# A change to a kernel

A Trainium2 kernel in raw Bass. Each change is traced through the code before it is run; then its result is given, and at the end why.

## The inputs

From the reference program:

~~~python
kernel_name = 'mk_gnn_resnorm_d2_gnn_r32_3a46ba'
~~~

The reference program's inputs, by name, type and shape:

~~~text
x: float32 [50000, 160]
src: int32 [25000]
dst: int32 [25000]
edge_attr_16: float32 [25000, 16]
edge_attr_4: float32 [25000, 4]
edge_attr_64: float32 [25000, 64]
node_vec1: float32 [50000, 1]
L0_gnn_lin1_ws: float32 [64, 64]
L0_gnn_lin1_wv: float32 [32, 32]
L0_gnn_fc_w1: float32 [64, 64]
L0_gnn_fc_w2: float32 [64, 224]
L0_gnn_sc_ws: float32 [64, 96]
L0_gnn_sc_wv: float32 [32, 32]
L0_gnn_lin2_ws: float32 [96, 96]
L0_gnn_lin2_wv: float32 [128, 32]
L1_gnn_Wfc1: float32 [16, 64]
L1_gnn_Wfc2: float32 [64, 192]
L1_gnn_Wsc0: float32 [64, 64]
L1_gnn_Wsc1: float32 [32, 32]
L1_gnn_Wl1_0: float32 [64, 64]
L1_gnn_Wl1_1: float32 [32, 32]
L1_gnn_Wl2_s: float32 [96, 64]
L1_gnn_Wl2_v: float32 [96, 32]
L1_gnn_Wa: float32 [96, 1]
~~~

## The kernel

This version passes the check below. Parts that the changes do not touch are left out, as marked.

~~~python
import math
import numpy as np
import concourse.bass as bass
from concourse import mybir
from contextlib import ExitStack
F32 = mybir.dt.float32
I32 = mybir.dt.int32
ALU = mybir.AluOpType
ACT = mybir.ActivationFunctionType
P = 128
N, E = 50000, 25000
S, V = 64, 32
D = S + 3 * V
M = S + 2 * V
PAIR = 2 * P
NP = -(-E // PAIR)
T = 4
GROUP = T * P
NG = -(-N // GROUP)
N_PAD = NG * GROUP
ROWS = N_PAD + PAIR
H = 64
EPS = 1e-5
WARM = 6
CHUNK = 2048
SHIFT = 11
NCLEAR = -(-N_PAD // CHUNK)
FLY = 2
BOUND = 16
EARLY = 15
LAYERS = [
    dict(R=64, W=224, SO=96, SG=96, ROW=192, cross=True),
    dict(R=16, W=192, SO=65, SG=64, ROW=162, cross=False),
]
PACK = [("fc1_0", 2 * H), ("fc1_1", 2 * H), ("fc2_0", 224), ("fc2_1", 384),
        ("lin1_m0", M), ("lin1_m1", M), ("lin1_z0", 2 * V), ("lin1_z1", 2 * V),
        ("mapA0", 128), ("mapA1", 97), ("mapB0", 96), ("mapB1", 96), ("mapC", 96),
        ("self_m0", 160), ("self_m1", 128), ("self_z0", 128), ("self_z1", 128)]
PLACE, at_ = {}, 0
for name_, cols_ in PACK:
    PLACE[name_] = slice(at_, at_ + cols_)
    at_ += cols_
PACKED = at_
def wait_count(eng, sem, n):
    if not isinstance(n, int) or n > 0:
        eng.wait_ge(sem, n)
def run_stages(eng, base, count, depth, stages, unroll=4):
    assert (count - depth) % unroll == 0
    for k in range(base, base + depth):
        for lag, f in stages:
            if k - lag >= base:
                f(k - lag, k - lag - base, (k - lag) % unroll)
    with eng.Fori(base + depth, base + count - unroll + 1, unroll) as i:
        for r in range(unroll):
            for lag, f in stages:
                f(i + (r - lag), i + (r - lag - base), (base + depth + r - lag) % unroll)
    for k in range(base + count, base + count + depth):
        for lag, f in stages:
            if k - lag < base + count:
                f(k - lag, k - lag - base, (k - lag) % unroll)
def first_of(u, ring):
    return NG + (u - NG) % ring
def landed(j, turn, ring, per=16):
    return (j - turn) * (per // ring) + per
def stored(n, turn, per=16):
    return per * len(range(turn, n, 4))
RING = 8
SHARED = 7
def shared(m):
    return isinstance(m, int) and m >= NG - SHARED
def program(nc, A, out):
    ctx = ExitStack()
    with ctx:
        def sb(name, shape, dt=F32):
            return ctx.enter_context(nc.sbuf_tensor(name, shape, dt))
        def two(name, shape, dt=F32):
            return [sb(f"{name}{u}", shape, dt) for u in range(2)] * (RING // 2)
        def four(name, shape, dt=F32):
            return [sb(f"{name}{u}", shape, dt) for u in range(4)] * (RING // 4)
        def eight(name, shape, dt=F32):
            return [sb(f"{name}{u}", shape, dt) for u in range(RING)]
        def sem(name):
            return ctx.enter_context(nc.semaphore(name))
        def sem4(name):
            return [sem(f"{name}{u}") for u in range(4)] * (RING // 4)
        def dram(name, shape):
            return nc.dram_tensor(name, shape, F32, kind="Internal").ap()
        x1_rows = dram("x1_rows", (N_PAD, D))
        base_rows = dram("base_rows", (N_PAD, D))
        table = [dram(f"table{l}", (ROWS, LAYERS[l]["ROW"])) for l in range(2)]
        ident = sb("ident", [P, P])
        weights = sb("weights", [P, PACKED])
        def packed(name, rows=P):
            return weights[0:rows, PLACE[name]]
        fc1 = [packed("fc1_0"), packed("fc1_1")]
        fc2 = [packed(f"fc2_{l}") for l in range(2)]
        lin1_m = [packed(f"lin1_m{l}") for l in range(2)]
        lin1_z = [packed(f"lin1_z{l}") for l in range(2)]
        mapA = [packed(f"mapA{l}") for l in range(2)]
        mapB = [packed(f"mapB{l}") for l in range(2)]
        mapC = packed("mapC", 3 * V)
        self_m = [packed(f"self_m{l}") for l in range(2)]
        self_z = [packed(f"self_z{l}") for l in range(2)]
        zeros = sb("zeros", [P, 16 * 192])
        earlier = sb("earlier", [P, PAIR])
        spare_row = sb("spare_row", [P, NP, 2])
        spare_i = sb("spare_i", [P, NP, 2], I32)
        minus_half = sb("minus_half", [P, 2 * T])
        dst_all = sb("dst_all", [P, NP * 2], I32)
        attr_all = sb("attr_all", [P, NP * 2, 6])
        ea_all = sb("ea_all", [P, NP * 2, 6])
        row_all = sb("row_all", [P, NP * 2], I32)
        dst_f = sb("dst_f", [P, NP * 2])
        to_spare = sb("to_spare", [P, NP * 2])
        a_all = sb("a_all", [P, NG, T])
        half_a = sb("half_a", [P, NG, T])
# ... lines 117 to 168 left out
        ps = ctx.enter_context(nc.psum_tensor("ps", [P, 8 * 512], F32))
        def bank(b, n=512):
            return ps[:, b * 512:b * 512 + n]
# ... lines 172 to 179 left out
        def rows_of(b, n):
            return ps[:, b * 512:(b + 2) * 512].rearrange("p (t c) -> p t c", t=T)[:, :, 0:n]
# ... lines 182 to 285 left out
        for l in range(2):
            SG = LAYERS[l]["SG"]
# ... lines 288 to 290 left out
        def planes(ap):
            return ap.rearrange("p t (i c) -> p t i c", c=V)
        block = ctx.enter_context(nc.Block())
        @block.sync
        def _(sp):
# ... lines 296 to 301 left out
            for l in range(2):
                base = l * NP
                def load_attr(j, m, u, early=False):
                    if l == 0 and isinstance(m, int) and m < EARLY and not early:
                        return
                    wait_count(sp, s_hid, j - 7)
                    R2 = 2 * LAYERS[l]["R"]
                    sp.dma_start(attrT[u][0:R2, :], A[f"attrT{l}"][bass.ds(m, 1)].rearrange("a k e -> k (a e)")).then_inc(s_attr[u], 16)
                def load_dst_row(j, m, u, early=False):
                    if l == 0 and isinstance(m, int) and m < EARLY and not early:
                        return
                    wait_count(sp, s_same, j - 7)
                    sp.dma_start(dst_row[u][:, :], A["dst_row"][bass.ds(m, 1), :].partition_broadcast(P)).then_inc(s_drow[u], 16)
                def clear_chunk(k):
                    n = min(CHUNK, N_PAD - k * CHUNK)
                    sp.dma_start(table[0][k * CHUNK:k * CHUNK + n, :].rearrange("(p r) c -> p (r c)", p=P),
                                 zeros[:, 0:n // P * LAYERS[0]["ROW"]]).then_inc(s_zero0[k % 4], 16)
                def clear_table0():
# ... lines 320 to 322 left out
                    for k in range(NCLEAR):
# ... lines 324 to 326 left out
                        clear_chunk(k)
                        if k >= 4 and k % 2 == 0 and 8 + (k - 4) // 2 < EARLY:
                            j = 8 + (k - 4) // 2
                            load_attr(j, j, j % RING, early=True)
# ... lines 331 to 334 left out
                def clear_table1(j, m, u):
                    if not (isinstance(m, int) and m >= NP - 8):
                        sp.wait_ge(s_scat[u % 4], landed(j, u % 4, 4, 32))
                    sp.dma_start(table[1][bass.ds(m * GROUP, GROUP), :].rearrange("(p t) c -> p (t c)", t=T),
                                 zeros[:, 0:T * LAYERS[1]["ROW"]]).then_inc(s_zero1, 16)
                def load_x1(g, m, u):
                    wait_count(sp, s_bstore[u], landed(g - RING, first_of(u, RING), RING))
                    sp.sem_inc(s_sptick, 1)
                    sp.dma_start(x1g[u][:, :, :].rearrange("p t c -> p (t c)"),
                                 x1_rows[bass.ds(m * GROUP, GROUP), :].rearrange("(p t) c -> p (t c)", t=T)).then_inc(s_x1[u], 32)
                def store_base(g, m, u):
                    sp.wait_ge(s_z1, 2 * (g + 1 - NG))
                    sp.dma_start(base_rows[bass.ds(m * GROUP, GROUP), :].rearrange("(p t) c -> p (t c)", t=T),
                                 x1g[u][:, :, :].rearrange("p t c -> p (t c)")).then_inc(s_bstore[u], 16)
                def pair_landed(j, m, u):
                    sp.wait_ge(s_scat[u % 4], landed(j, u % 4, 4, 32))
                    sp.sem_inc(s_sptick, 1)
                assert NP == NG
                if l == 0:
                    clear_table0()
                else:
                    sp.wait_ge(s_attr0, 1)
                    for u in range(4):
                        sp.wait_ge(s_store[u], stored(NG, u))
                if l == 0:
                    run_stages(sp, base, NP, 18, [(0, load_attr), (0, load_dst_row), (8, clear_table1)], RING)
                else:
                    run_stages(sp, base, NP, 10, [(10, pair_landed), (4, store_base), (0, load_x1),
                                                  (0, load_attr), (0, load_dst_row)], RING)
                W = LAYERS[l]["ROW"]
                def load_turned(g, m, u):
                    wait_count(sp, s_xb, g - 7)
                    sp.dma_start(xzT[u][:, :], A["xzT"][bass.ds(m, 1)].rearrange("a k n -> k (a n)")).then_inc(s_nxT[u], 16)
                def load_base(g, m, u):
                    wait_count(sp, s_res, g - 7)
                    sp.sem_inc(s_sptick, 1)
                    sp.dma_start(x1g[u][:, :, :].rearrange("p t c -> p (t c)"),
                                 base_rows[bass.ds(m * GROUP, GROUP), :].rearrange("(p t) c -> p (t c)", t=T)).then_inc(s_base[u], 16)
                def load_table(g, m, u):
                    if isinstance(m, int) and m == 0:
                        for v in range(4):
                            sp.wait_ge(s_scat[v], stored((l + 1) * NP, v, 32))
                    if l == 0:
                        wait_count(sp, s_f, g - 7)
                        sp.sem_inc(s_sptick, 1)
                    wait_count(sp, s_res if l else s_fhalf, g - 7)
                    sp.sem_inc(s_sptick, 1)
                    sp.dma_start(tab2[u // 2][:, u % 2, 0:T * W],
                                 table[l][bass.ds(m * GROUP, GROUP), :].rearrange("(p t) c -> p (t c)", t=T)).then_inc(s_nx[u], 16)
                def store_last():
                    to = x1_rows if l == 0 else out
                    for m in range(NG - SHARED, NG):
                        u = (l * NG + m) % RING
                        sp.wait_ge(s_y, l * NG + m + 1)
                        sp.wait_ge(s_yrest, SHARED * l + m - (NG - SHARED) + 1)
                        sp.dma_start(to[m * GROUP:(m + 1) * GROUP, :].rearrange("(p t) c -> p (t c)", t=T),
                                     y[u][:, :, :].rearrange("p t c -> p (t c)")).then_inc(s_store[u], 16)
                if l == 0:
                    run_stages(sp, 0, NG, 10, [(0, load_turned), (1, load_table)], RING)
                    store_last()
                    sp.dma_start(table[1][N_PAD:ROWS, :].rearrange("(p t) c -> p (t c)", p=P),
                                 zeros[:, 0:2 * LAYERS[1]["ROW"]]).then_inc(s_zero1, 16)
                else:
                    for u in range(RING):
                        sp.wait_ge(s_bstore[u], landed(2 * NG - RING + (u - 2 * NG) % RING, first_of(u, RING), RING))
                    run_stages(sp, NG, NG, 10, [(0, load_base), (2, load_table)], RING)
                    store_last()
            for u in range(4):
                sp.wait_ge(s_store[u], stored(2 * NG, u))
        @block.gpsimd
        def _(pool):
# ... lines 406 to 408 left out
            nc.gpsimd.memset(minus_and_two[:, :, :], 2.0)
            nc.gpsimd.iota(spare_i[:, :, :], pattern=[[0, NP], [P, 2]], base=N_PAD, channel_multiplier=1).then_inc(s_step, 1)
            pool.wait_ge(s_step, 1)
            nc.gpsimd.affine_select(out=ident[:, :], in_=ident[:, :], compare_op=ALU.not_equal, fill=1.0,
                                    base=0, pattern=[[-1, P]], channel_multiplier=1)
            nc.gpsimd.affine_select(out=earlier[:, P:PAIR], in_=earlier[:, P:PAIR], compare_op=ALU.is_gt, fill=0.0,
                                    base=0, pattern=[[-1, P]], channel_multiplier=1)
            nc.gpsimd.tensor_copy(spare_row[:, :, :], spare_i[:, :, :]).then_inc(s_pconst, 1)
            for l in range(2):
                rows, width = (A["x_rows"], D + 1) if l == 0 else (x1_rows, D)
                def gather(j):
                    wait_count(pool, s_xgT, j - RING + 1)
                    if l == 0:
                        wait_count(pool, s_ea, j - RING + 1)
                    for t in range(2):
                        at = (j - l * NP) * 2 + t
                        pool.indirect_dma_start(
                            out=xg[j % RING][:, t, 0:width], out_offset=None, in_=rows,
                            in_offset=bass.IndirectOffsetOnAxis(ap=src_all[:, at:at + 1], axis=0)).then_inc(s_gather[j % RING], 16)
                def scatter(j):
                    pool.wait_ge(s_sumsb, j + 1)
# ... lines 430 to 433 left out
                    if j == 0:
                        pool.wait_ge(s_zspare, 16)
                    if l == 0 and j < BOUND:
                        pool.wait_ge(s_cleared, need[j])
                    if l == 0 and j == BOUND:
                        pool.wait_ge(s_cleared, NCLEAR)
                    if j == NP:
                        pool.wait_ge(s_zero1, 16 * (NG + 1))
                    W = LAYERS[l]["ROW"]
                    for t in range(2):
                        at = (j - l * NP) * 2 + t
                        pool.indirect_dma_start(
                            out=table[l], out_offset=bass.IndirectOffsetOnAxis(ap=row_all[:, at:at + 1], axis=0),
                            in_=sums[j % 4][:, t, 0:W], in_offset=None, compute_op=ALU.add).then_inc(s_scat[j % 4], 16)
                if l == 0:
                    pool.wait_ge(s_src, 16)
                else:
                    for u in range(4):
                        pool.wait_ge(s_store[u], stored(NG, u))
# ... lines 453 to 461 left out
                def powers(g, m, u):
# ... lines 463 to 472 left out
                    ts(var_in[:, :], both[:, :, 1], 4.0 / D, 4.0 * EPS, ALU.mult, ALU.add).then_inc(s_p2, 2)
                    ts(minus_and_two[:, 0, :], both[:, :, 0], -1.0, None, ALU.mult)
                    pool.wait_ge(s_p2, g + 1)
                    tt(var4[:, :], var_in[:, :], apart2[:, :], ALU.add).then_inc(s_p3, 2)
# ... lines 477 to 481 left out
                def factor(g, m, u):
                    if u % 2 == 0:
                        return
                    tt = nc.gpsimd.tensor_tensor
                    h = u // 2
                    q = small2[h]
                    pool.wait_ge(s_q2, g + 1 - NG)
                    tt(q[:, 1, :, :], a_all[:, bass.ds(m - 1, 2), :], q[:, 1, :, :], ALU.mult).then_inc(s_q3, 2)
                    pool.wait_ge(s_q3, g + 1 - NG)
                    tt(q[:, 2, :, :], q[:, 1, :, :], tab1_2[h][:, :, :, 0], ALU.mult).then_inc(s_q4, 2)
                    pool.wait_ge(s_q4, g + 1 - NG)
                    tt(q[:, 3, :, :], q[:, 2, :, :], q[:, 1, :, :], ALU.mult).then_inc(s_q5, 2)
                def tanh_argument(g, m, u):
                    wait_count(pool, s_fhalf, g - 3)
                    pool.sem_inc(s_ptick, 1)
                    pool.wait_ge(s_added, g + 1)
                    pool.sem_inc(s_ptick, 1)
                    half = half_a[:, bass.ds(m, 1), :].rearrange("p g t -> p (g t)").unsqueeze(2).to_broadcast([P, T, V])
                    nc.gpsimd.tensor_tensor(gate[u][:, :, :], tab[u][:, :, S:96], half, ALU.mult).then_inc(s_arg, 1)
                def gated_half(g, m, u):
                    pool.wait_ge(s_scgate, g + 1)
                    pool.sem_inc(s_ptick, 1)
                    wait_count(pool, s_y, g - 7)
                    b = slice(T // 2, T)
                    nc.gpsimd.tensor_tensor(planes(res[u][:, b, S:D]), planes(tab[u][:, b, 96:192]),
                                            gate[u][:, b, :].unsqueeze(2).to_broadcast([P, T // 2, 3, V]), ALU.mult).then_inc(s_fhalf, 1)
                if l == 0:
                    run_stages(pool, 0, NG, 18, [(3, gated_half), (0, tanh_argument), (6, powers)], RING)
                else:
                    run_stages(pool, NG, NG, 10, [(0, factor), (5, powers)], RING)
        @block.tensor
        def _(pe):
# ... lines 514 to 518 left out
            for l in range(2):
                L = LAYERS[l]
                SO, R2 = L["SO"], 2 * L["R"]
                def turn_x(j, m, u):
                    pe.wait_ge(s_gather[u], landed(j, u, RING, 32))
                    pe.wait_ge(s_xz, j + 1)
                    wait_count(pe, s_xgTsb, j)
                    for t in range(2):
                        turn(xgT_ps[:, t, :], xg[u][:, t, 0:M], ident[:, :])
                    turn(xgT_ps[0:2 * V, 2, :], xz[u][:, :, :], ident[:, :]).then_inc(s_xgT, 1)
                def hidden(j, m, u):
                    pe.wait_ge(s_attr[u], landed(j, u, RING))
                    wait_count(pe, s_hidsb, j)
                    mm(hidT_ps, fc1[l][:, :], attrT[u][:, :], start=True, stop=True).then_inc(s_hid, 1)
                def first_map(j, m, u):
                    pe.wait_ge(s_xgTsb, j + 1)
                    wait_count(pe, s_hs, j)
                    pe.wait_ge(s_hidsb, j + 1)
                    for t in range(2):
                        mm(h_ps[:, t, 0:M], xgT[u][:, t, :], lin1_m[l][:, :], start=True, stop=True)
                    mm(h_ps[:, :, M:D], xgT[u][:, 2, :], lin1_z[l][:, :], start=True, stop=True).then_inc(s_h, 1)
                def edge_weights(j, m, u):
                    wait_count(pe, s_mid, j)
                    if l == 0:
                        for t in range(2):
                            q = slice(t * H, (t + 1) * H)
                            last = mm(w_ps[0][:, t, :], hidT[u][q, :], fc2[0][q, :], start=True, stop=True)
                    else:
                        last = mm(w_ps[1].rearrange("p t c -> p (t c)"), hidT[u][:, :], fc2[1][:, :], start=True, stop=True)
                    last.then_inc(s_wd, 1)
                def turn_mid(j, m, u):
                    pe.wait_ge(s_mid, j + 1)
                    wait_count(pe, s_midTsb, j)
                    for c in range(2):
                        for t in range(2):
                            last = turn(midT_ps[:, 2 * c + t, :], mid[u][:, t, c * P:(c + 1) * P], ident[:, :])
                    if L["cross"]:
                        for t in range(2):
                            last = turn(midT_ps[0:96, 4 + t, :], mid[u][:, t, 256:352], ident[:, :])
                    last.then_inc(s_midT, 1)
                def second_map(j, m, u):
                    pe.wait_ge(s_midTsb, j + 1)
                    wait_count(pe, s_ms, j)
                    wait_count(pe, s_mv, j)
                    for t in range(2):
                        mm(o_ps[l][:, t, 0:SO + V], midT[u][:, t, :], mapA[l][:, :], start=t == 0, stop=not L["cross"],
                           skip_group_check=True)
                        last = mm(o_ps[l][:, t, SO + V:SO + 4 * V], midT[u][:, 2 + t, :], mapB[l][:, :], start=False,
                                  stop=not L["cross"], skip_group_check=True)
                        if L["cross"]:
                            last = mm(o_ps[l][:, t, SO:SO + 3 * V], midT[u][0:96, 4 + t, :], mapC[:, :], start=False,
                                      stop=True, skip_group_check=True)
                    last.then_inc(s_o, 1)
                def sum_pair(j, m, u):
                    pe.wait_ge(s_ms, j + 1)
                    pe.wait_ge(s_mv, j + 1)
                    pe.wait_ge(s_same, j + 1)
                    wait_count(pe, s_sumsb, j)
                    if isinstance(j, int) and j == 0:
                        pe.wait_ge(s_need1, 1)
                    mm(sum_ps[l][:, 0, :], same0[u][:, :], msg[l][u][:, 0, :], start=True, stop=False)
                    mm(sum_ps[l][:, 0, :], same1[u][:, 0:P], msg[l][u][:, 1, :], start=False, stop=True)
                    mm(sum_ps[l][:, 1, :], same1[u][:, P:PAIR], msg[l][u][:, 1, :], start=True, stop=True).then_inc(s_sum, 1)
                def turn1(g, b, u):
                    pe.wait_ge(s_x1[u], landed(g, first_of(u, RING), RING, 32))
                    pe.wait_ge(s_x1z, g + 1 - NG)
                    wait_count(pe, s_nTsb, 2 * (g - NG) + b)
                    for t in range(2):
                        last = turn(x1T_ps[:, t * P:(t + 1) * P], x1g[u][:, 2 * b + t, 0:M], ident[:, :])
                    if b == 0:
                        last = turn(z1T_ps, x1z[u][:, :, :], ident[:, :])
                    last.then_inc(s_nT, 1)
                def nodes1(g, b, u):
                    v = u % 4
                    pe.wait_ge(s_nTsb, 2 * (g - NG) + b + 1)
                    wait_count(pe, s_z1, 2 * (g - NG) + b)
                    for t in range(2):
                        q = slice((2 * b + t) * P, (2 * b + t + 1) * P)
                        mm(n1_ps[:, t, 0:M], xT[v][:, q], self_m[1][:, :], start=True, stop=True)
                    mm(n1_ps[:, :, M:D], z1T[v][:, :], self_z[1][:, b * 2 * V:(b + 1) * 2 * V], start=True, stop=True).then_inc(s_n1, 1)
                def turn1a(g, m, u):
                    turn1(g, 0, u)
                def turn1b(g, m, u):
                    turn1(g, 1, u)
                def nodes1a(g, m, u):
                    nodes1(g, 0, u)
                def nodes1b(g, m, u):
                    nodes1(g, 1, u)
                if l == 1:
                    pe.wait_ge(s_added, NG)
                    for _ in range(2 * WARM):
                        mm(ps[:, 0:512], ident[:, :], zeros[:, 0:512], start=True, stop=True)
                    pe.wait_ge(s_res, NG)
                if l == 0:
                    run_stages(pe, 0, NP, 10, [(1, first_map), (0, hidden), (1, edge_weights), (0, turn_x),
                                               (3, second_map), (2, turn_mid), (5, sum_pair)], RING)
                else:
                    run_stages(pe, NP, NP, 10, [(1, first_map), (0, hidden), (1, edge_weights), (2, nodes1a), (0, turn_x),
                                                (1, turn1a), (3, second_map), (2, turn_mid), (1, turn1b),
                                                (2, nodes1b), (5, sum_pair)], RING)
                def nodes0(g, m, u):
                    pe.wait_ge(s_nxT[u], landed(g, u, RING))
                    wait_count(pe, s_added, g - 1)
                    o = n0_ps[u]
                    for t in range(T):
                        mm(o[:, t, 0:160], xT[u][:, t * P:(t + 1) * P], self_m[0][:, :], start=True, stop=True)
                    for b in range(2):
                        last = mm(o[:, 2 * b:2 * b + 2, 160:192], zT[u][:, :], self_z[0][:, b * 2 * V:(b + 1) * 2 * V],
                                  start=True, stop=True)
                    last.then_inc(s_np, 1)
                def turn_back(g, m, u):
                    wait_count(pe, s_res, g - 1)
                    for t in range(T):
                        turn(x0_ps[u][:, t, 0:M], xT[u][:, t * P:(t + 1) * P], ident[:, :])
                    for b in range(2):
                        q = slice(b * 2 * V, (b + 1) * 2 * V)
                        last = turn(x0_ps[u][:, 2 * b:2 * b + 2, M:D], zT[u][q, :], ident[q, q])
                    last.then_inc(s_xb, 1)
                if l == 0:
                    pe.wait_ge(s_sumsb, NP)
                    for _ in range(WARM):
                        mm(ps[:, 0:512], ident[:, :], zeros[:, 0:512], start=True, stop=True)
                    run_stages(pe, 0, NG, 10, [(0, nodes0), (3, turn_back)], RING)
        @block.scalar
        def _(act):
            copy = nc.scalar.copy
            for u in range(RING):
                act.dma_start(attrT[u][0:2 * LAYERS[0]["R"], :],
                              A["attrT0"][u:u + 1].rearrange("a k e -> k (a e)")).then_inc(s_attr[u], 16)
                act.dma_start(dst_row[u][:, :], A["dst_row"][u:u + 1, :].partition_broadcast(P)).then_inc(s_drow[u], 16)
            for l in range(2):
                L = LAYERS[l]
                SO, W = L["SO"], L["ROW"]
                def copy_h(j, m, u):
                    act.wait_ge(s_h, j + 1)
                    if not (isinstance(j, int) and j == (l + 1) * NP - 1):
                        act.wait_ge(s_hid, j + 2)
                    wait_count(act, s_mid, j - 1)
                    copy(hs[u][:, :, 0:D], h_ps[:, :, :])
                    copy(hs[u][:, :, D:D + 2 * V], h_ps[:, :, S:S + 2 * V]).then_inc(s_hs, 1)
                def hidden_act(j, m, u):
                    act.wait_ge(s_hid, j + 1)
                    wait_count(act, s_wd, j - 1)
                    nc.scalar.activation(hidT[u][:, :], hidT_ps, ACT.Silu).then_inc(s_hidsb, 1)
                def copy_z(j, m, u):
                    act.wait_ge(s_gather[u], landed(j, u, RING, 32))
                    wait_count(act, s_xgT, j - 1)
                    copy(xz[u][:, :, :], xg[u][:, :, M:D]).then_inc(s_xz, 1)
                def copy_xT(j, m, u):
                    act.wait_ge(s_xgT, j + 1)
                    wait_count(act, s_h, j - 1)
                    copy(xgT[u][:, 0:2, :], xgT_ps[:, 0:2, :])
                    copy(xgT[u][0:2 * V, 2, :], xgT_ps[0:2 * V, 2, :]).then_inc(s_xgTsb, 1)
                def copy_message(j, m, u):
                    act.wait_ge(s_o, j + 1)
                    wait_count(act, s_sum, j - 1)
                    copy(msg[l][u][:, :, 0:SO], o_ps[l][:, :, 0:SO]).then_inc(s_ms, 1)
                def copy_midT(j, m, u):
                    act.wait_ge(s_midT, j + 1)
                    wait_count(act, s_o, j - 1)
                    last = copy(midT[u][:, 0:4, :], midT_ps[:, 0:4, :])
                    if L["cross"]:
                        last = copy(midT[u][0:96, 4:6, :], midT_ps[0:96, 4:6, :])
                    last.then_inc(s_midTsb, 1)
                def copy_sums(j, m, u):
                    act.wait_ge(s_sum, j + 1)
                    wait_count(act, s_scat[u % 4], landed(j - 4, u % 4, 4, 32))
                    copy(sums[u][:, :, 0:W], sum_ps[l][:, :, :]).then_inc(s_sumsb, 1)
                def copy_z1(g, m, u):
                    act.wait_ge(s_x1[u], landed(g, first_of(u, RING), RING, 32))
                    wait_count(act, s_nT, 2 * (g - 1 - NG))
                    copy(x1z[u][:, :, :], x1g[u][:, :, M:D]).then_inc(s_x1z, 1)
                def copy_nT(g, b, u):
                    v = u % 4
                    act.wait_ge(s_nT, 2 * (g - NG) + b + 1)
                    wait_count(act, s_n1, 2 * (g - NG - 3) + b)
                    last = copy(xT[v][:, 2 * b * P:2 * (b + 1) * P], x1T_ps)
                    if b == 0:
                        last = copy(z1T[v][:, :], z1T_ps)
                    last.then_inc(s_nTsb, 1)
                def copy_nTa(g, m, u):
                    copy_nT(g, 0, u)
                def copy_nTb(g, m, u):
                    copy_nT(g, 1, u)
                if l == 0:
                    run_stages(act, 0, NP, 10, [(0, copy_z), (1, copy_h), (0, hidden_act), (0, copy_xT),
                                                (3, copy_message), (2, copy_midT), (5, copy_sums)], RING)
                else:
                    run_stages(act, NP, NP, 10, [(0, copy_z), (1, copy_h), (0, hidden_act), (0, copy_xT),
                                                 (1, copy_nTa), (3, copy_message), (2, copy_midT), (0, copy_z1),
                                                 (1, copy_nTb), (5, copy_sums)], RING)
                def gates(g, m, u):
                    act.wait_ge(s_added, g + 1)
                    wait_count(act, s_y, g - 7)
                    for t in range(T):
                        a = a_all[:, bass.ds(m, 1), t:t + 1].rearrange("p g t -> p (g t)")
                        last = nc.scalar.activation(res[u][:, t, 0:S], tab[u][:, t, 0:S], ACT.Silu, scale=a)
                    last.then_inc(s_silu, 1)
                    act.wait_ge(s_arg, g + 1)
                    nc.scalar.activation(gate[u][:, :, :], gate[u][:, :, :], ACT.Tanh).then_inc(s_gate, 1)
                def normalise(g, m, u):
                    act.wait_ge(s_shift, g + 1)
                    wait_count(act, s_store[u], landed(g - 4, u % 4, 4))
                    for t in range(T // 2 if shared(m) else T):
                        last = nc.scalar.activation(y[u][:, t, :], res[u][:, t, :], ACT.Identity,
                                                    scale=rstd[u][:, t:t + 1], bias=shift[u][:, t:t + 1])
                    last.then_inc(s_y, 1)
                def store(g, m, u):
                    if shared(m):
                        return
                    act.wait_ge(s_y, g + 1)
                    act.sem_inc(s_atick, 1)
                    to = x1_rows if l == 0 else out
                    act.dma_start(to[bass.ds(m * GROUP, GROUP), :].rearrange("(p t) c -> p (t c)", t=T),
                                  y[u][:, :, :].rearrange("p t c -> p (t c)")).then_inc(s_store[u], 16)
                run_stages(act, l * NG, NG, 10 if l else 18, ([(8, normalise), (9, store), (0, gates)] if l == 0 else [(9, store), (8, normalise)]), RING)
        @block.vector
        def _(dve):
            tt, stt = nc.vector.tensor_tensor, nc.vector.scalar_tensor_tensor
            nc.vector.memset(zeros[:, :], 0.0).then_inc(s_fill, 1)
            for u in range(2):
                nc.vector.memset(xgT[u][:, :, :], 0.0)
                nc.vector.memset(msg[1][u][:, :, 161:162], 1.0)
            dve.wait_ge(s_w, 16)
            for w, f in scales:
                last = nc.vector.tensor_scalar(w, w, f, None, ALU.mult)
            last.then_inc(s_scaled, 1)
            dve.wait_ge(s_all, 48)
            dve.wait_ge(s_pconst, 1)
            nc.vector.tensor_scalar(half_a[:, :, :], a_all[:, :, :], 0.5, None, ALU.mult).then_inc(s_half, 1)
            nc.vector.tensor_copy(dst_f[:, :], dst_all[:, :]).then_inc(s_dstf, 1)
            dve.wait_ge(s_dstf, 1)
            tt(to_spare[:, :], spare_row[:, :, :].rearrange("p j t -> p (j t)"), dst_f[:, :], ALU.subtract).then_inc(s_tsp, 1)
            dve.wait_ge(s_tsp, 1)
            dve.wait_ge(s_pairs, 16)
            nc.vector.tensor_reduce(last_dst[:, :], dst_pair[:, :], mybir.AxisListType.X, ALU.max).then_inc(s_last, 1)
            dve.wait_ge(s_lastT, 1)
            nc.vector.tensor_copy(last_row[:, :], bank(7)[0:1, 0:NP]).then_inc(s_need1, 1)
            dve.wait_ge(s_need1, 1)
            nc.vector.tensor_scalar(chunk_of[:, :], last_row[:, :], SHIFT, None, ALU.arith_shift_right).then_inc(s_need2, 1)
            dve.wait_ge(s_need2, 1)
            nc.vector.tensor_scalar(cleared_need[:, :], chunk_of[:, :], 1, None, ALU.add).then_inc(s_need, 1)
            for l in range(2):
                L = LAYERS[l]
                SO = L["SO"]
                def scale_attr(j, m, u):
                    dve.wait_ge(s_gather[u], landed(j, u, RING, 32))
                    at = bass.ds(m * 2, 2)
                    a = xg[u][:, :, D:D + 1].to_broadcast([P, 2, 6])
                    tt(ea_all[:, at, :], attr_all[:, at, :], a, ALU.mult).then_inc(s_ea, 1)
                def products(j, m, u):
                    dve.wait_ge(s_hs, j + 1)
                    if l == 0:
                        dve.wait_ge(s_ea, j + 1)
                    wait_count(dve, s_midT, j - 1)
                    h, w, o = hs[u], w_ps[l], mid[u]
                    hv = h[:, :, S:D + 2 * V].rearrange("p t (i c) -> p t i c", c=V)
                    def comp(k):
                        return ea_all[:, bass.ds(m * 2, 2), k:k + 3].unsqueeze(3).to_broadcast([P, 2, 3, V])
                    def e0(t):
                        return ea_all[:, bass.ds(m * 2 + t, 1), 0:1].rearrange("p a b -> p (a b)")
# ... lines 780 to 784 left out
                    last = tt(dot[u][:, :, :], prod[u][:, :, 0:V], prod[u][:, :, V:2 * V], ALU.add)
                    last.then_inc(s_dot1, 1)
                    dve.wait_ge(s_wd, j + 1)
                    tt(o[:, :, 192:256], h[:, :, 0:S], w[:, :, 64:128], ALU.mult)
                    for t in range(2):
                        stt(o[:, t, 0:S], h[:, t, 0:S], e0(t), w[:, t, 0:S], ALU.mult, ALU.mult)
                    dve.wait_ge(s_dot1, j + 1)
                    tt(dot[u][:, :, :], dot[u][:, :, :], prod[u][:, :, 2 * V:3 * V], ALU.add).then_inc(s_dot2, 1)
                    if L["cross"]:
                        tt(crossA[u][:, :, :], crossA[u][:, :, :], crossB[u][:, :, :], ALU.subtract).then_inc(s_cross, 1)
                    for t in range(2):
                        stt(o[:, t, 96:192].rearrange("p (i c) -> p i c", c=V), hv[:, t, 0:3, :], e0(t),
                            w[:, t:t + 1, 128:160].to_broadcast([P, 3, V]), ALU.mult, ALU.mult)
                    dve.wait_ge(s_dot2, j + 1)
                    last = tt(o[:, :, S:S + V], dot[u][:, :, :], w[:, :, 160:192], ALU.mult)
                    if L["cross"]:
                        dve.wait_ge(s_cross, j + 1)
                        last = tt(planes(o[:, :, 256:352]), planes(crossA[u][:, :, :]),
                                  w[:, :, 192:224].unsqueeze(2).to_broadcast([P, 2, 3, V]), ALU.mult)
                    last.then_inc(s_mid, 1)
                def message_vectors(j, m, u):
                    dve.wait_ge(s_ms, j + 1)
                    wait_count(dve, s_sum, j - 1)
                    e1 = ea_all[:, bass.ds(m * 2, 2), 1:4].unsqueeze(3).to_broadcast([P, 2, 3, V])
                    p32 = o_ps[l][:, :, SO + 3 * V:SO + 4 * V].unsqueeze(2).to_broadcast([P, 2, 3, V])
                    tt(planes(pe1[u][:, :, :]), p32, e1, ALU.mult).then_inc(s_pe1, 1)
                def message_sum(j, m, u):
                    dve.wait_ge(s_pe1, j + 1)
                    tt(msg[l][u][:, :, SO:SO + 3 * V], pe1[u][:, :, :], o_ps[l][:, :, SO:SO + 3 * V], ALU.add).then_inc(s_mv, 1)
                def compare(j, m, u):
                    dve.wait_ge(s_drow[u], landed(j, u, RING))
                    wait_count(dve, s_sum, j - 3)
                    def dst(t):
                        return dst_f[:, bass.ds(m * 2 + t, 1)]
                    nc.vector.tensor_scalar(same0[u][:, :], dst_row[u][:, 0:P], dst(0), None, ALU.is_equal)
                    nc.vector.tensor_scalar(same1[u][:, :], dst_row[u][:, :], dst(1), None, ALU.is_equal).then_inc(s_same, 1)
                def mark_later(j, m, u):
                    dve.wait_ge(s_same, j + 1)
                    dve.sem_inc(s_dtick, 1)
                    ttr = nc.vector.tensor_tensor_reduce
                    ttr(out=junk[:, 0:P], in0=same0[u][:, :], in1=earlier[:, P:PAIR], scale=1.0, scalar=0.0,
                        op0=ALU.mult, op1=ALU.max, accum_out=is_later[u][:, 0:1])
                    ttr(out=junk[:, P:], in0=same1[u][:, :], in1=earlier[:, :], scale=1.0, scalar=0.0,
                        op0=ALU.mult, op1=ALU.max, accum_out=is_later[u][:, 1:2]).then_inc(s_later, 1)
                def step_rows(j, m, u):
                    dve.wait_ge(s_later, j + 1)
                    tt(step[u][:, :], is_later[u][:, :], to_spare[:, bass.ds(m * 2, 2)], ALU.mult).then_inc(s_stepd, 1)
                def choose_rows(j, m, u):
                    dve.wait_ge(s_stepd, j + 1)
                    at = bass.ds(m * 2, 2)
                    tt(row_all[:, at], step[u][:, :], dst_f[:, at], ALU.add).then_inc(s_row, 1)
                def add_self(g, m, b, u):
                    dve.wait_ge(s_n1, 2 * (g - NG) + b + 1)
                    for t in range(2):
                        a = a_all[:, bass.ds(m, 1), 2 * b + t:2 * b + t + 1].rearrange("p g t -> p (g t)")
                        last = stt(x1g[u][:, 2 * b + t, :], n1_ps[:, t, :], a, x1g[u][:, 2 * b + t, :], ALU.mult, ALU.add)
                    last.then_inc(s_z1, 1)
                def add_self_a(g, m, u):
                    add_self(g, m, 0, u)
                def add_self_b(g, m, u):
                    add_self(g, m, 1, u)
                if l == 0:
                    run_stages(dve, 0, NP, 10, [
                        (4, message_vectors), (0, scale_attr), (2, compare), (4, message_sum), (2, mark_later),
                        (1, products), (2, step_rows), (3, choose_rows)], RING)
                else:
                    run_stages(dve, NP, NP, 10, [
                        (4, message_vectors), (2, compare), (4, message_sum), (2, add_self_a), (1, products), (2, add_self_b)], RING)
                if l == 0:
                    dve.wait_ge(s_hid, NP)
                    for u in range(RING):
                        last = nc.vector.memset(attrT[u][:, :], 0.0)
                    last.then_inc(s_attr0, 1)
                def add_table(g, m, u):
                    dve.wait_ge(s_np, g + 1)
                    dve.wait_ge(s_nx[u], landed(g, u, RING))
                    tt(tab[u][:, :, :], n0_ps[u], tab[u][:, :, :], ALU.add).then_inc(s_added, 1)
                def scale_gates(g, m, u):
                    dve.wait_ge(s_gate, g + 1)
                    half = half_a[:, bass.ds(m, 1), :].rearrange("p g t -> p (g t)").unsqueeze(2).to_broadcast([P, T, V])
                    stt(gate[u][:, :, :], gate[u][:, :, :], 1.0, half, ALU.add, ALU.mult).then_inc(s_scgate, 1)
                def gated0(g, m, u):
                    dve.wait_ge(s_scgate, g + 1)
                    wait_count(dve, s_y, g - 7)
                    a = slice(0, T // 2)
                    tt(planes(res[u][:, a, S:D]), planes(tab[u][:, a, 96:192]),
                       gate[u][:, a, :].unsqueeze(2).to_broadcast([P, T // 2, 3, V]), ALU.mult).then_inc(s_f, 1)
                def residual0(g, m, u):
                    dve.wait_ge(s_f, g + 1)
                    dve.sem_inc(s_dtick, 1)
                    dve.wait_ge(s_fhalf, g + 1)
                    dve.sem_inc(s_dtick, 1)
                    dve.wait_ge(s_xb, g + 1)
                    dve.wait_ge(s_silu, g + 1)
                    tt(res[u][:, :, :], res[u][:, :, :], x0_ps[u], ALU.add).then_inc(s_res, 1)
                def normalise_rest(g, m, u):
                    if shared(m):
                        dve.wait_ge(s_shift, g + 1)
                        dve.wait_ge(s_store[u], landed(g - 4, u % 4, 4))
                        for t in range(T // 2, T):
                            last = nc.vector.tensor_scalar(y[u][:, t, :], res[u][:, t, :], rstd[u][:, t:t + 1], shift[u][:, t:t + 1],
                                                           ALU.mult, ALU.add)
                        last.then_inc(s_yrest, 1)
                def mean_factor(g, m, u):
                    if u % 2 == 0:
                        return
                    h = u // 2
                    q = small2[h]
                    for v in (u - 1, u):
                        dve.wait_ge(s_nx[v], landed(g + v - u, v, RING))
                    nc.vector.tensor_scalar(q[:, 0, :, :], tab1_2[h][:, :, :, 161], 1.0, None, ALU.max).then_inc(s_q1, 2)
                    dve.wait_ge(s_q1, g + 1 - NG)
                    nc.vector.reciprocal(q[:, 1, :, :], q[:, 0, :, :]).then_inc(s_q2, 2)
                def table_row1(g, m, u):
                    dve.wait_ge(s_base[u], landed(g, first_of(u, RING), RING))
                    dve.wait_ge(s_q5, g + 1 - NG)
                    wait_count(dve, s_y, g - 7)
                    for t in range(T):
                        last = stt(res[u][:, t, :], tab1[u][:, t, 1:161], small2[u // 2][:, 3, u % 2, t:t + 1], x1g[u][:, t, :],
                                   ALU.mult, ALU.add)
                    last.then_inc(s_res, 1)
                def stats_of(g, m, u):
                    dve.wait_ge(s_res, g + 1)
                    wait_count(dve, s_shift, g - 6 - u % 2)
                    for t in range(T):
                        last = nc.vector.bn_stats(stats[u][:, t, :], res[u][:, t, :])
                    last.then_inc(s_bn, 1)
                if l == 0:
                    run_stages(dve, 0, NG, 18, [(2, scale_gates), (0, add_table), (2, gated0), (4, residual0), (5, stats_of), (7, normalise_rest)], RING)
                else:
                    run_stages(dve, NG, NG, 10, [(0, mean_factor), (3, stats_of), (2, table_row1), (7, normalise_rest)], RING)
def weights_of(g):
    w = np.zeros((P, PACKED), np.float32)
    def put(name, row, col, block):
        at = PLACE[name].start + col
        w[row:row + block.shape[0], at:at + block.shape[1]] = block
    for l, (w1, w2, l1s, l1v, scs, scv) in enumerate([
            ("L0_gnn_fc_w1", "L0_gnn_fc_w2", "L0_gnn_lin1_ws", "L0_gnn_lin1_wv", "L0_gnn_sc_ws", "L0_gnn_sc_wv"),
            ("L1_gnn_Wfc1", "L1_gnn_Wfc2", "L1_gnn_Wl1_0", "L1_gnn_Wl1_1", "L1_gnn_Wsc0", "L1_gnn_Wsc1")]):
        R, SG, SO = LAYERS[l]["R"], LAYERS[l]["SG"], LAYERS[l]["SO"]
# ... lines 925 to 933 left out
        for t in range(T):
            put(f"self_z{l}", t * V, t * V, g[scv])
        wv = g["L1_gnn_Wl2_v" if l else "L0_gnn_lin2_wv"]
        put(f"mapA{l}", 96, SO, wv[64:96])
        for row, block in ((0, wv[64:96]), (32, wv[64:96]), (64, wv[0:64])):
            put(f"mapB{l}", row, min(row, 64), block)
    put("mapA0", 0, 0, g["L0_gnn_lin2_ws"])
    put("mapA1", 0, 0, g["L1_gnn_Wa"])
# ... lines 942 to 945 left out
def kernel(**inputs):
# ... lines 947 to 956 left out
    def edges(v, fill=0):
        p = np.full((NP * PAIR,) + v.shape[1:], fill, v.dtype)
        p[:E] = v
        return p.reshape((NP, 2, P) + v.shape[1:])
# ... lines 961 to 976 left out
    aps = {k[3:]: nc.dram_tensor(k, v.shape, mybir.dt.from_np(v.dtype), kind="ExternalInput").ap()
           for k, v in arrays.items()}
    out = nc.dram_tensor("out_rows", (N_PAD, D), F32, kind="ExternalOutput").ap()
# ... lines 980 to 984 left out
~~~

## The check

Each version is built for the chip and then run in the instruction-level simulator with its race detector on. The run must end, and the outputs must be finite and agree with the reference within bounds. A version can fail by a data race, a semaphore race, a deadlock, NaN or inf, wrong values, a read of memory that it has not written, or a refusal by the build. The simulator fills memory that was never written with NaN and refuses most reads of bytes that still belong to an earlier tile.

## Change 1, to the kernel above

~~~diff
--- before.py
+++ after.py
@@ -44,12 +44,15 @@
 def wait_count(eng, sem, n):
     if not isinstance(n, int) or n > 0:
         eng.wait_ge(sem, n)
-def run_stages(eng, base, count, depth, stages, unroll=4):
+def run_stages(eng, base, count, depth, stages, unroll=4, ramp=0, fixed=()):
     assert (count - depth) % unroll == 0
-    for k in range(base, base + depth):
-        for lag, f in stages:
-            if k - lag >= base:
-                f(k - lag, k - lag - base, (k - lag) % unroll)
+    first = []
+    for n, (lag, f) in enumerate(stages):
+        for j in range(depth - lag):
+            pace = 1 if f in fixed else min(1, j / ramp if ramp else 1)
+            first.append((j + lag * pace, lag, n, j, f))
+    for _, _, _, j, f in sorted(first, key=lambda w: w[:4]):
+        f(base + j, j, (base + j) % unroll)
     with eng.Fori(base + depth, base + count - unroll + 1, unroll) as i:
         for r in range(unroll):
             for lag, f in stages:
@@ -611,11 +614,11 @@
                     pe.wait_ge(s_res, NG)
                 if l == 0:
                     run_stages(pe, 0, NP, 10, [(1, first_map), (0, hidden), (1, edge_weights), (0, turn_x),
-                                               (3, second_map), (2, turn_mid), (5, sum_pair)], RING)
+                                               (3, second_map), (2, turn_mid), (5, sum_pair)], RING, 6)
                 else:
                     run_stages(pe, NP, NP, 10, [(1, first_map), (0, hidden), (1, edge_weights), (2, nodes1a), (0, turn_x),
                                                 (1, turn1a), (3, second_map), (2, turn_mid), (1, turn1b),
-                                                (2, nodes1b), (5, sum_pair)], RING)
+                                                (2, nodes1b), (5, sum_pair)], RING, 6, (turn1a, turn1b, nodes1a, nodes1b))
                 def nodes0(g, m, u):
                     pe.wait_ge(s_nxT[u], landed(g, u, RING))
                     wait_count(pe, s_added, g - 1)
@@ -702,11 +705,11 @@
                     copy_nT(g, 1, u)
                 if l == 0:
                     run_stages(act, 0, NP, 10, [(0, copy_z), (1, copy_h), (0, hidden_act), (0, copy_xT),
-                                                (3, copy_message), (2, copy_midT), (5, copy_sums)], RING)
+                                                (3, copy_message), (2, copy_midT), (5, copy_sums)], RING, 6)
                 else:
                     run_stages(act, NP, NP, 10, [(0, copy_z), (1, copy_h), (0, hidden_act), (0, copy_xT),
                                                  (1, copy_nTa), (3, copy_message), (2, copy_midT), (0, copy_z1),
-                                                 (1, copy_nTb), (5, copy_sums)], RING)
+                                                 (1, copy_nTb), (5, copy_sums)], RING, 6, (copy_nTa, copy_nTb, copy_z1))
                 def gates(g, m, u):
                     act.wait_ge(s_added, g + 1)
                     wait_count(act, s_y, g - 7)
@@ -846,10 +849,10 @@
                 if l == 0:
                     run_stages(dve, 0, NP, 10, [
                         (4, message_vectors), (0, scale_attr), (2, compare), (4, message_sum), (2, mark_later),
-                        (1, products), (2, step_rows), (3, choose_rows)], RING)
+                        (1, products), (2, step_rows), (3, choose_rows)], RING, 6)
                 else:
                     run_stages(dve, NP, NP, 10, [
-                        (4, message_vectors), (2, compare), (4, message_sum), (2, add_self_a), (1, products), (2, add_self_b)], RING)
+                        (4, message_vectors), (2, compare), (4, message_sum), (2, add_self_a), (1, products), (2, add_self_b)], RING, 6, (add_self_a, add_self_b))
                 if l == 0:
                     dve.wait_ge(s_hid, NP)
                     for u in range(RING):
~~~

### Trace

1. The diff, hunk by hunk.
 - `run_stages`: gains `ramp` and `fixed`. Its first `depth` trips become a list sorted by (`j + lag * pace`, lag, n, j), with pace `min(1, j / ramp)`. Loop and tail are unchanged.
 - PE, both layers: ramp 6; in layer 1 `turn1a/b` and `nodes1a/b` are fixed. PSUM views: `xgT_ps`, `hidT_ps`, `h_ps`, `w_ps`, `midT_ps`, `o_ps`, `sum_ps`.
 - ACT, both layers: ramp 6; `copy_nTa/b` and `copy_z1` are fixed.
 - DVE, both edge runs: ramp 6; `add_self_a/b` are fixed.
 - No buffer, bank, shape or semaphore increment changes. The SP and Pool calls keep ramp 0. Only the order in the prologue moves.

2. Coverage of the new list. `for j in range(depth - lag)` with depth 10 gives j = 0..9 for lag 0, 0..8 for lag 1, 0..7 for lag 2, 0..6 for lag 3 and 0..4 for lag 5. The old loop ran k = 0..9 with `k - lag >= base`, which is the same set. The Fori starts at k = 10, so lag 5 starts there at j = 5 and lag 3 at j = 7. Nothing is dropped or doubled, and each stage keeps j ascending. `f(base + j, j, (base + j) % unroll)` matches the old arguments. Counts therefore agree at the seam, and only order across stages needs a check.

3. Ramp 0 calls. Pace is `min(1, 1)` = 1, so the key is j + lag, the old k. Within one k the tie is now broken by lag and then by list place, where it used to be list place alone. For SP layer 1 the old order at k = 10 belongs to the loop, and at k = 4 `load_x1(4)` now comes before `store_base(0)`. `store_base(0)` waits for `s_z1`, which `load_x1(4)` does not supply and does not need. `load_x1` waits for `s_bstore` only from g - RING on, and `load_x1(NG+8)` has key 8 while `store_base(NG+0)` has key 4. That reordering closes.

4. PE, layer 0, keys by hand. For j = 0 pace is 0, so every stage has key 0 and the order is by lag: `hidden(0)`, `turn_x(0)`, `first_map(0)`, `edge_weights(0)`, `turn_mid(0)`, `second_map(0)`, `sum_pair(0)`. For j = 1 the keys are 1, 1.17, 1.33, 1.5 and 1.83, so `hidden(1)` (key 1) follows `sum_pair(0)`. For j = 6 the keys are 6, 7, 8 and 9, the full lag. In the old order `hidden(1)` and `turn_x(1)` were in trip k = 1, before `turn_mid(0)` in trip k = 2.

5. ACT, layer 0. At j = 0 the order is `copy_z(0)`, `hidden_act(0)`, `copy_xT(0)`, `copy_h(0)`, `copy_midT(0)`, `copy_message(0)`, `copy_sums(0)`, and then the j = 1 items. DVE at j = 0: `scale_attr(0)`, `products(0)`, `compare(0)`, `mark_later(0)`, `step_rows(0)`, `choose_rows(0)`, `message_vectors(0)`, `message_sum(0)`.

6. First instructions run by hand. `hidden(0)` needs `s_attr[0]` >= 16, and the ACT DMA supplies it. It raises `s_hid` to 1. `hidden_act(0)` raises `s_hidsb` to 1. After the gather, `copy_z(0)` raises `s_xz`, `turn_x(0)` raises `s_xgT`, and `copy_xT(0)` raises `s_xgTsb`. `first_map(0)` passes `s_xgTsb` 1 and `s_hidsb` 1 and raises `s_h` to 1. `edge_weights(0)` has no positive `s_mid` wait and raises `s_wd` to 1.

7. Question: can `turn_mid(0)` be satisfied from here? It begins `pe.wait_ge(s_mid, j + 1)`, that is `s_mid` >= 1. The increment is the last one in `products(0)`, whose first line is `dve.wait_ge(s_hs, j + 1)`. `s_hs` is raised by `copy_h(0)`.

8. `copy_h(0)` waits for `s_h` >= 1, which is met, and then `if not (isinstance(j, int) and j == (l + 1) * NP - 1): act.wait_ge(s_hid, j + 2)`. NP is ceil(25000/256) = 98, so j = 0 is not the exempt 97, and the wait asks for `s_hid` >= 2. The second increment of `s_hid` is made by `hidden(1)` on PE.

9. By step 4, `hidden(1)` stands after `turn_mid(0)`, `second_map(0)` and `sum_pair(0)` in PE's program. The wait in `turn_mid(0)` is a PE instruction ahead of it. The Trainium skill's TensorE page says MATMULs start and complete in program order and that only LDWEIGHTS is pulled ahead. Its overview gives each engine its own instruction stream, so `hidden(1)` cannot pass the blocked wait. The cycle is: PE `turn_mid(0)` on `s_mid` 1; DVE `products(0)` on `s_hs` 1; ACT `copy_h(0)` on `s_hid` 2; PE `hidden(1)` behind `turn_mid(0)`.

10. Could another increment break the cycle? In the printed code `s_hid` is incremented only in `hidden`, `s_hs` only in `copy_h`, and `s_mid` only in `products`. The left-out lines of `products` (780 to 784) sit after its `s_hs` wait and before the `s_mid` increment, so they cannot release it. The set-up lines 514 to 518 of PE are not printed. An extra early increment there would shift every later count, including the exact `s_hid` >= NP guard before `memset(attrT...)`, and the diff does not touch them.

11. Why the base passes this point: the old k = 1 issues `first_map(0)` and then `hidden(1)`, which waits for `s_hidsb` >= 1 (already met), so `s_hid` is 2 before PE reaches `turn_mid(0)` in k = 2. The one-pair lead of `hidden` over `copy_h` is exactly what pace 0 removes.

12. Other small j. At j = 1, `hidden(2)` has key 2 while `turn_mid(1)` has key 1.33, so the same cycle would appear. At j = 2, `turn_mid(2)` has key 2.67 against key 3 for `hidden(3)`, again the same. At j = 3, `turn_mid(3)` has key 4.0 and `hidden(4)` also 4; lag 0 sorts first, so it closes from there. Layer 1 has the same keys and the same wait, but is never reached.

13. Could a race be met first? Before the stall, `first_map(0)` follows `s_hidsb` 1, so its write comes after `hidden_act(0)` has read `hidT_ps`. `copy_h(0)` issues no read, since it is held. `turn_x(0)` and `edge_weights(0)` each run once on fresh PSUM. The DVE ops of the edge run before `products(0)` are `scale_attr(0)` only, gated by `s_gather[0]` >= 32. The ring slots are all in first use, so no reuse hazard exists yet.

14. Weighing: the cycle in steps 7 to 9 does not depend on timing, since each engine stops at its first pair in layer 0. Nothing ahead of it fails. The forecast is a hang with `s_hid` at 1, `s_h` at 1, and `s_hs` and `s_mid` at 0.

Verdict before the run: it deadlocks (chance of passing: 2 in 100).

### Result

The version deadlocked.

~~~text
DeadlockException: Deadlock detected!
simulate(): machine quiescent with 50 timeline(s) still parked — deadlock:
  core 0 I-1566: parked on SemWait { wait: SyncWait { sync_type: semaphore, id: 180, ant_name: Some("pair_sums_copied"), wait_mode: sem_ge_imm, wait_value: Some(1), wait_reg: None }, receive_overhead_ns: 8 }
  core 0 I-5371: parked on SemWait { wait: SyncWait { sync_type: semaphore, id: 165, ant_name: Some("products_ready"), wait_mode: sem_ge_imm, wait_value: Some(1), wait_reg: None }, receive_overhead_ns: 29 }
  core 0 I-74: parked on SemWait { wait: SyncWait { sync_type: semaphore, id: 175, ant_name: Some("same_dst_ready"), wait_mode: sem_ge_imm, wait_value: Some(1), wait_reg: None }, receive_overhead_ns: 0 }
[cut]
~~~

## Trying a fix

Steps 7 to 9 found it: `products_ready` >= 1 is `turn_mid(0)`; `pair_sums_copied` and `same_dst_ready` >= 1 only follow. For pairs 0-2 `turn_mid(j)` already orders `hidden(j+1)` after `copy_h(j)`, making its wait needless. From pair 6, lag ties also reverse `first_map`/`hidden` and `copy_h`/`hidden_act`; list order must return.

~~~diff
--- before.py
+++ after.py
@@ -51,5 +51,5 @@
         for j in range(depth - lag):
             pace = 1 if f in fixed else min(1, j / ramp if ramp else 1)
-            first.append((j + lag * pace, lag, n, j, f))
+            first.append((j + lag * pace, lag if j < ramp else 0, n, j, f))
     for _, _, _, j, f in sorted(first, key=lambda w: w[:4]):
         f(base + j, j, (base + j) % unroll)
@@ -655,5 +655,5 @@
                 def copy_h(j, m, u):
                     act.wait_ge(s_h, j + 1)
-                    if not (isinstance(j, int) and j == (l + 1) * NP - 1):
+                    if not (isinstance(j, int) and (j < l * NP + 3 or j == (l + 1) * NP - 1)):
                         act.wait_ge(s_hid, j + 2)
                     wait_count(act, s_mid, j - 1)
~~~

Pairs 0 to 2 now reach `s_hs` without `hidden(j+1)`, which still follows through `s_mid`. At pair 3 the keys tie at 4 and `hidden(4)` precedes `turn_mid(3)`, so its wait closes. Between items that are both of pair 6 or later, and in calls with ramp 0, ties return to the old list order. The remaining risk is a bank shared in the left-out PSUM views, or a Pool order in the left-out lines; the other printed waits close. Chance of passing: 83 in 100.

The patched version passed the check.

The pass confirms that the edge runs no longer deadlock; it was not run on a chip. The patch cures the fault and keeps the paced order, but `hidden(j+1)` for the first three pairs of each layer still follows `products(j)`, as the ramp orders it. The literal 3 counts the pairs below half of ramp 6, so it has to follow the ramp; issuing `hidden` earlier in `run_stages` could keep the wait in `copy_h`. No run tested the tie-break hunk alone.

## Why change 1 failed

Each engine runs its own stream in order, and PE pulls only LDWEIGHTS ahead, as the skill pages state. A wait that looks ahead therefore needs its producer placed, in the producer's own stream, before every instruction that depends on the waiter. In the passing kernel, trip k = 1 put `hidden(1)` ahead of `turn_mid(0)`. A chip should hang on the failing order too (not run).

The trace in hindsight. Steps 7 to 9 decided it, and step 11 names what protected the old order.

Step 3 is too narrow. "Ramp 0 calls ... That reordering closes" tests only SP in layer 1. ACT's layer 0 node run, `[(8, normalise), (9, store), (0, gates)]`, also has ramp 0. There `gates(8)` and `normalise(0)` both have key 8, and lag 0 goes first; `gates(8)` waits for `s_y` 1, raised first, in the printed code, by `normalise(0)` behind it. By that code it is a second deadlock, masked by the first (not run). The patched version lacks it, since its key gives every ramp 0 item a tie of 0 and then goes by list place; the try names the restored order but not this cycle.

Step 10 rested on left-out PE lines; the parked "products_ready" wait fits its assumption.

Step 12 stops at "it closes from there", which settles the look-ahead cycle only. From pair 6 the tie by lag also put `hidden(7)` before `first_map(6)`, against the list order; whether that alone would fail rests on the left-out PSUM views.

Step 13 is false in "The ring slots are all in first use": the early `load_attr(8)` on SP waits only for `s_hid` 1, which `hidden(0)` raises, and then refills `attrT[0]`. That wait orders the refill after the read by `hidden(0)`, so no race comes of it.

Step 14 says that "each engine stops at its first pair". That holds for PE, ACT and DVE only: `load_dst_row` on SP has no `s_same` wait before pair 8 (`j - 7`).

To carry over. When a change reorders the prologue of a staged pipeline, list each engine's new order and follow every wait, ahead (`j + 2`) or back (`g - 7`), to its producers, through other engines too: none may stand behind that wait in its own stream. Do so for every caller of the shared scheduler, including those that keep the default arguments.
